# A change to a kernel

A Trainium2 kernel in raw Bass. Each change is traced through the code before it is run; then its result is given, and at the end why.

## The inputs

From the reference program:

~~~python
kernel_name = 'mk_cond_resid_d4_seqx_r4_8ca259'
~~~

The reference program's inputs, by name, type and shape:

~~~text
x: float32 [64, 64, 512]
itok_B_0_3: int32 [64]
itok_B_0_6: int32 [64]
itok_B_0_7: int32 [64]
itok_B_1_198: int32 [64]
L0_cond_W_base: float32 [512, 512]
L0_cond_Wt: float32 [512, 512]
L0_cond_A: float32 [4, 16, 512]
L0_cond_B_w: float32 [4, 512, 16]
L0_cond_Wp: float32 [512, 512]
L0_cond_scaling: float32 [4]
L1_cond_W: float32 [512, 512]
L1_cond_A: float32 [8, 16, 512]
L1_cond_Bm: float32 [8, 512, 16]
L1_cond_scalings: float32 [8]
L2_cond_weights: float32 [8, 64, 64]
L3_cond_weights: float32 [200, 64, 64]
~~~

## The kernel

This version passes the check below. Parts that the changes do not touch are left out, as marked.

~~~python
from contextlib import ExitStack
import concourse.bass as bass
from concourse import mybir
ALU = mybir.AluOpType
ACT = mybir.ActivationFunctionType
F32 = mybir.dt.float32
F32R = mybir.dt.float32r
I32 = mybir.dt.int32
PART = 128
BATCH = 64
SEQ = 64
D = 512
RANK = 16
E0 = 4
E1 = 8
E2 = 8
E3 = 200
KC = D // PART
PAIRS = BATCH * SEQ // PART
QUAD = 4
QUADS = PAIRS // QUAD
W3_FIRST = 12
W3_TURN = 4
CROSSED = 2
R0 = E0 * RANK
R1 = E1 * RANK
EF = E0 * E1
ZR = 4 * RANK
W2J = E2 * SEQ // PART
def wait(eng, sem, value):
    if not isinstance(value, int) or value > 0:
        eng.wait_ge(sem, value)
def build(nc, x, e0_ids, e1_ids, e2_ids, e3_ids, w_base, w_t, a0, b0, w_p, s0, w1, a1, b1, s1, w2, w3, out):
    ctx = ExitStack()
    with ctx:
        def sb(name, shape, dt=F32, of=ctx):
            return of.enter_context(nc.sbuf_tensor(name, shape, dt))
        def sem(name):
            return ctx.enter_context(nc.semaphore(name))
        v_table = nc.dram_tensor("v_table", [EF * RANK + R1, D], F32, kind="Internal").ap()
# ... lines 41 to 47 left out
        one = sb("one", [1, PART])
# ... lines 49 to 64 left out
        g01 = sb("g01", [PART, 2, KC, D], F32R)
        second = ExitStack()
        wb_sb = sb("wb_sb", [PART, KC, D], of=second)
        wt_sb = sb("wt_sb", [PART, KC, D], of=second)
        second.close()
        u_sel = [sb(f"u_sel{n}", [PART, KC, 2, ZR // 2]) for n in range(QUAD)]
# ... lines 71 to 73 left out
        third = ExitStack()
        wpT = sb("wpT", [PART, KC, D], of=third)
        third.close()
        yy = [sb(f"yy{u}", [PART, KC, 2, PART], F32R) for u in range(QUAD)]
        wb = sb("wb", [PART, 2, KC, D], F32R)
        g1 = sb("g1", [PART, 2, KC, D], F32R)
# ... lines 80 to 94 left out
        cross_sum = sb("cross_sum", [PART, R0])
        cross = sb("cross", [PART, 2, R0])
        v0g1_low = sb("v0g1_low", [R0, D])
        v0g1 = sb("v0g1", [PART, D])
# ... lines 99 to 109 left out
        y_ps = ctx.enter_context(nc.psum_tensor("y_ps", [PART, QUAD, D], F32))
        o_ps = [ctx.enter_context(nc.psum_tensor(f"o_ps{n}", [PART, D], F32)) for n in range(QUAD)]
        bank = [y_ps[:, 0, :], y_ps[:, 1, :], y_ps[:, 2, :], o_ps[2][:, :],
                o_ps[0][:, :], o_ps[1][:, :], y_ps[:, 3, :], o_ps[3][:, :]]
        ones_set = sem("ones_set")
        ident_set = sem("ident_set")
# ... lines 116 to 124 left out
        w3_in = [sem(f"w3_in{n}") for n in range(3)]
        w3_more = sem("w3_more")
        w1_plus, wb_plus = sem("w1_plus"), sem("wb_plus")
        b_scaled = sem("b_scaled")
        w3_plus = sem("w3_plus")
        setup_ps = sem("setup_ps")
        setup_act = sem("setup_act")
        setup_dve = sem("setup_dve")
        table_out = sem("table_out")
        iota_set, code_step, code_set, rows_set = sem("iota_set"), sem("code_step"), sem("code_set"), sem("rows_set")
        v_rows_set = sem("v_rows_set")
        w2_placed = sem("w2_placed")
        p_done, p_set = sem("p_done"), sem("p_set")
        x_in = [sem(f"x_in{h}") for h in range(2)]
        y_done, yh_set, yl_set = sem("y_done"), sem("yh_set"), sem("yl_set")
        yf_set = sem("yf_set")
        u_placed = sem("u_placed")
        z_done, z_set = sem("z_done"), sem("z_set")
        v_in = sem("v_in")
        v_done = sem("v_done")
        o_done, o_set, o_set_dve = sem("o_done"), sem("o_set"), sem("o_set_dve")
        o_out = [sem(f"o_out{h}") for h in range(2)]
        x_rows = x.rearrange("(n b) s d -> n (b s) d", b=2).rearrange("n p d -> p n d")
        out_rows = out.rearrange("(n b) s d -> n (b s) d", b=2).rearrange("n p d -> p n d")
        w3_flat = w3.rearrange("e c d -> (e c) d")
        ORDER = {"g1_0": 0, "g1_0d": 2, "g1_1": 1, "g1_2": 2, "g1_3": 6, "wpT_0": 0, "wpT_1": 1, "wpT_2": 2, "wpT_3": 6,
                 "a1T": 0, "a0T": 2, "w2T": 1, "vu": 6, "vuT": 0, "gu1T": 2, "v1": 1, "cross": 6,
                 "gu1": 2, "v0g1": 6,
                 "g01_0": 4, "g01_1": 5, "v_0": 1, "v_1": 2, "v_2": 0, "v_3": 6, "g01_2": 3, "g01_3": 7}
        ACT_STEPS = ["g1_0", "g1_0d", "g1_1", "wb_high_1", "g1_2", "g1_3", "wpT_0", "wb_high_2", "wpT_2", "a1T", "wb_high_3",
                     "vu", "v0T", "gu1T", "v1", "vuT", "gu1", "v0g1", "v0g1_both",
                     "g01_0", "g01_1", "g01_2", "g01_3"]
        DVE_STEPS = ["wb_high_0", "wb_high_0d", "wb_low_0", "g1_0", "g1_0d", "g1_1", "wb_low_1", "g1_2", "g1_3",
                     "wpT_1", "wb_low_2", "wpT_3", "a0T", "a1T", "w2T_0", "w2T", "wb_low_3",
                     "vuT", "cross_lows", "cross", "cross_even", "cross_odd", "v0g1",
                     "v_2", "v_1", "v_3", "v_0",
                     "g01_0", "g01_1", "g01_2", "g01_3"]
        ACT_DONE = {name: n + 1 for n, name in enumerate(ACT_STEPS)}
        DVE_DONE = {name: n + 1 for n, name in enumerate(DVE_STEPS)}
        place = {name: n for n, name in enumerate(ORDER)}
        def y_of(u):
            at = D // 2 * (u % 2)
            return y_ps[:, u // 2 * 2:u // 2 * 2 + 2, at:at + D // 2].rearrange("p b (k t) -> p b k t", k=KC)
        p_bank = y_ps[:, 1, 0:QUAD * SEQ]
        def crossed(i):
            return not isinstance(i, int) or i >= CROSSED
        def token_rows(i, u, b):
            at = SEQ * ((b + u) % 2 if crossed(i) else b)
            return slice(at, at + SEQ)
        last_halves = (o_ps[QUAD - 1][:, 0:D // 2], y_ps[:, 2, 0:D // 2])
        def y_count(i, u):
            return u + 1 if isinstance(i, int) and i == 0 else QUAD * i + (u + 2) % QUAD + 1
        def z_rows(u, b):
            at = SEQ // 2 * (2 * (u % 2) + (b + u // 2) % 2)
            return slice(at, at + SEQ // 2)
        def bank_of(name):
            return bank[ORDER[name]]
        block = ctx.enter_context(nc.Block())
        @block.sync
        def _(sp):
            w1_rows = w1.rearrange("(c p) (k d) -> p k c d", p=PART, d=PART)
            wb_rows = w_base.rearrange("(c p) d -> p c d", p=PART)
            wp_rows = w_p.rearrange("(c p) d -> p c d", p=PART)
            def load_wb(k):
                sp.dma_start(wb_sb[:, k, :], wb_rows[:, k, :]).then_inc(wb_in[k], 16)
            for k in range(KC):
                sp.dma_start(w1_sb[:, k, :, :], w1_rows[:, k, :, :]).then_inc(w1_in[k], 16)
                if k < 2:
                    load_wb(k)
            for h in range(2):
                sp.dma_start(wp_sb[:, 2 * h:2 * h + 2, :], wp_rows[:, 2 * h:2 * h + 2, :]).then_inc(wp_in[h], 16)
            load_wb(2)
            sp.dma_start(a1_sb[:, :], a1.rearrange("f r d -> (f r) d")).then_inc(a1_in, 16)
            sp.dma_start(a0_sb[:, :], a0.rearrange("e r d -> (e r) d")).then_inc(a0_in, 16)
# ... lines 199 to 205 left out
            def load(i, h):
                if isinstance(i, int) and i < 2:
                    wait(sp, y_done, 2 * i * (h + 1))
                else:
                    wait(sp, y_done, QUAD * (i - 1) + QUAD - 2 * h)
                sp.dma_start(x_raw[:, 2 * h:2 * h + 2, :],
                             x_rows[:, bass.ds(QUAD * i + 2 * h, 2), :]).then_inc(x_in[h], 16)
            def store_last(u):
                if u % 2 == 1 and u < QUAD - 1:
                    sp.wait_ge(o_set_dve, 2 * (QUADS - 1) + 1)
                else:
                    sp.wait_ge(o_set, 2 * (QUADS - 1) + (u + 1) // 2 + 1)
                sp.dma_start(out_rows[:, PAIRS - QUAD + u, :], o_sb[:, u, :]).then_inc(o_out[u // 2], 16)
            def store(i, h):
                sp.wait_ge(o_set, 2 * i + h + 1)
                sp.wait_ge(o_set_dve, 2 * i + h + 1)
                sp.dma_start(out_rows[:, bass.ds(QUAD * i + 2 * h, 2), :],
                             o_sb[:, 2 * h:2 * h + 2, :]).then_inc(o_out[h], 16)
# ... lines 224 to 235 left out
            store(0, 0)
            def turn(i, more=True):
                store(i - 1, 1)
                if more:
                    for h in (1, 0):
                        load(i + 2, h)
                store(i, 0)
            with sp.Fori(1, QUADS - 2) as i:
                turn(i)
            turn(QUADS - 2, more=False)
            store(QUADS - 2, 1)
            for u in range(QUAD - 1):
                store_last(u)
            for half in range(2):
                if half == 0:
                    sp.wait_ge(o_set_dve, 2 * QUADS)
                else:
                    sp.wait_ge(o_set, 2 * QUADS + 1)
                to = slice(D // 2 * half, D // 2 * half + D // 2)
                sp.dma_start(out_rows[:, PAIRS - 1, to], o_sb[:, QUAD - 1, to]).then_inc(o_out[1], 16)
            for h in range(2):
                sp.wait_ge(o_out[h], 16 * (QUADS - 1) + 32 + 16 * h)
        @block.gpsimd
        def _(pool):
# ... lines 260 to 270 left out
            def gather_w3(pairs):
                for j in pairs:
                    pool.indirect_dma_start(
                        out=w3_all[:, j, :], out_offset=None, in_=w3_flat,
                        in_offset=bass.IndirectOffsetOnAxis(ap=w3_rows[:, j:j + 1], axis=0)
                    ).then_inc(w3_in[min(j // QUAD, 2)] if j < W3_FIRST else w3_more, 16)
            def fetch_v(i):
                wait(pool, v_done, 2 * QUAD * i)
                for h in range(2):
                    pool.indirect_dma_start(
                        out=v_sel[:, h, :], out_offset=None, in_=v_table,
                        in_offset=bass.IndirectOffsetOnAxis(ap=v_rows[:, h, i:i + 1], axis=0)
                    ).then_inc(v_in, 16)
            def place_u(i, h):
                code = pool.value_load(ef_code2[0:1, bass.ds(QUAD // 2 * i + h, 1)], min_val=0, max_val=(E0 * E1) ** 4 - 1)
                for u in range(2):
                    for b in range(2):
                        at = 5 * (2 * u + b)
                        for part, e in ((0, (code >> at) & (E0 - 1)), (1, ((code >> (at + 2)) & (E1 - 1)) + E0)):
                            nc.gpsimd.tensor_copy(
                                u_sel[2 * h + u][:, :, b, RANK * part:RANK * part + RANK],
                                u_tab[:, :, bass.ds(e, 1), :].rearrange("p k a r -> p k (a r)")
                            ).then_inc(u_placed, 1)
            def plus_wb(k):
                pool.wait_ge(wb_in[k], 16)
                blk = wb_sb[:, k, PART * k:PART * k + PART]
                nc.gpsimd.tensor_tensor(blk, blk, ident[:, :], ALU.add).then_inc(wb_plus, 1)
# ... lines 298 to 314 left out
            def gather_turn(i):
                first = W3_FIRST + W3_TURN * i
                if first < PAIRS:
                    wait(pool, w3_more, 16 * W3_TURN * i)
                    gather_w3(range(first, first + W3_TURN))
            pool.wait_ge(z_done, 1)
# ... lines 321 to 337 left out
        def _(act):
            for n, t in enumerate((e0_ids, e1_ids, e2_ids, e3_ids)):
                act.dma_start(ids_row[:, n, :], t.partition_broadcast(1)).then_inc(ids_in, 16)
            def read(name, dst, src):
                act.wait_ge(setup_ps, place[name] + 1)
                nc.scalar.activation(dst, src, ACT.Copy).then_inc(setup_act, 1)
            def high(dst, src):
                nc.scalar.activation(dst, src, ACT.Copy).then_inc(setup_act, 1)
            def high_wb(k):
                act.wait_ge(wb_plus, k + 1)
                high(wb[:, 0, k, :], wb_sb[:, k, :])
            def read_g1(k):
                read(f"g1_{k}", g1[:, 0, k, :], bank_of(f"g1_{k}"))
            read("g1_0", g1[:, 0, 0, PART:], bank_of("g1_0")[:, PART:])
            read("g1_0d", g1[:, 0, 0, 0:PART], bank_of("g1_0d")[:, 0:PART])
            read_g1(1)
            high_wb(1)
            for k in range(2, KC):
                read_g1(k)
            read("wpT_0", wpT[:, 0, :], bank_of("wpT_0"))
            high_wb(2)
            read("wpT_2", wpT[:, 2, :], bank_of("wpT_2"))
            read("a1T", a1T[:, 0, :, :].rearrange("p k r -> p (k r)"), bank_of("a1T"))
            high_wb(3)
            read("vu", vu[:, :], bank_of("vu"))
            vuT = bank_of("vuT").rearrange("p (k m r) -> p k m r", k=KC, m=2)
            read("vuT", v0T[:, :, 0, :], vuT[:, :, 0, :])
            read("gu1T", gu1T[:, :], bank_of("gu1T"))
            read("v1", v1[:, :].rearrange("p (n s) -> p s n", s=KC),
                 bank_of("v1").rearrange("p (s n) -> p s n", s=KC))
            act.wait_ge(setup_dve, DVE_DONE["vuT"])
            read("vuT", u_tab[:, :, 0:E0, :].rearrange("p k e r -> p k (e r)"), vuT[:, :, 1, :])
            read("gu1", u_tab[:, :, E0:, :].rearrange("p k f r -> p k (f r)"),
                 bank_of("gu1").rearrange("p (k r) -> p k r", k=KC))
            def high_y(i, u):
                act.wait_ge(yf_set, y_count(i, u))
                wait(act, o_done, QUAD * (i - 1) + u + 1)
                nc.scalar.activation(yy[u][:, :, 0, :], y_all[u][:, :, :], ACT.Copy).then_inc(yh_set, 1)
            def copy_p(i):
                act.wait_ge(p_done, 2 * QUAD * (i + 1))
                wait(act, y_done, QUAD * i)
                if crossed(i):
                    nc.scalar.activation(p_now[:, :, :].rearrange("p (v w) d -> p w v d", w=2),
                                         y_ps[:, 1:3, 0:2 * SEQ].rearrange("p w (v d) -> p w v d", d=SEQ),
                                         ACT.Copy).then_inc(p_set, 1)
                else:
                    nc.scalar.activation(p_now[:, :, :], p_bank.rearrange("p (n d) -> p n d", d=SEQ),
                                         ACT.Copy).then_inc(p_set, 1)
            def copy_half_z(h):
                act.wait_ge(z_done, h + 1)
                nc.scalar.activation(z[:, h, :], y_ps[:, 0, SEQ * h:SEQ * h + SEQ], ACT.Copy).then_inc(z_set, 1)
            def copy_z(i, bank):
                act.wait_ge(z_done, i + 2)
                act.wait_ge(v_done, 2 * QUAD * i)
                nc.scalar.activation(z[:, :, :], bank[:, 0:2 * SEQ].rearrange("p (h t) -> p h t", h=2),
                                     ACT.Copy).then_inc(z_set, 1)
            def copy_out(i, u, by=None):
                if by is None:
                    act.wait_ge(o_done, QUAD * i + u + 1)
                else:
                    act.wait_ge(v_done, by)
                wait(act, o_out[u // 2], 16 * i)
                nc.scalar.activation(o_sb[:, u, :], o_ps[u][:, :], ACT.Copy).then_inc(o_set, 1)
            def turn(i, more=True):
                if more:
                    copy_p(i + 1)
                high_y(i, 3)
                copy_z(i, o_ps[0] if more else y_ps[:, 0, :])
                if more:
                    high_y(i + 1, 0)
                    copy_out(i, 0)
                    high_y(i + 1, 1)
                    copy_out(i, 2)
                    high_y(i + 1, 2)
            copy_p(0)
            read("v0g1", v0g1_low[:, :], bank_of("v0g1")[R0:, :])
            act.wait_ge(setup_dve, DVE_DONE["v0g1"])
            high(v0g1[R0:, :], v0g1[0:R0, :])
            def read_g01(k):
                read(f"g01_{k}", g01[:, 0, k, :], bank_of(f"g01_{k}"))
            high_y(0, 0)
            for k in range(2):
                read_g01(k)
            high_y(0, 1)
            for k in range(2, KC):
                read_g01(k)
            copy_half_z(0)
            copy_p(1)
            for u in range(2, QUAD):
                high_y(0, u)
            copy_half_z(1)
            for u in range(3):
                high_y(1, u)
            for u in (0, 2):
                copy_out(0, u, by=2 * QUAD)
            turn(1)
            with act.Fori(2, QUADS - 1) as i:
                turn(i)
            turn(QUADS - 1, more=False)
            copy_out(QUADS - 1, 0, by=2 * QUAD * QUADS)
            copy_out(QUADS - 1, 2)
            act.wait_ge(o_done, PAIRS + 1)
            act.wait_ge(o_out[1], 16 * (QUADS - 1))
            nc.scalar.activation(o_sb[:, QUAD - 1, D // 2:], last_halves[1], ACT.Copy).then_inc(o_set, 1)
        @block.vector
        def _(dve):
            def link(ins):
                steps[0] += 1
                ins.then_inc(code_step, 1)
                dve.wait_ge(code_step, steps[0])
            steps = [0]
            def find_w3_rows():
                dve.wait_ge(iota_set, 1)
                for b in range(2):
                    half = slice(SEQ * b, SEQ * b + SEQ)
                    plain = QUAD * CROSSED
                    link(nc.vector.tensor_scalar(lane64[half, :], lane[half, :], float(-SEQ * b), None, ALU.add))
                    link(nc.vector.scalar_tensor_tensor(
                        out=w3_rows[half, 0:plain], in0=ids[half, 3, 0:2 * plain].rearrange("p (j b) -> p b j", b=2)[:, b],
                        scalar=float(SEQ), in1=lane64[half, 0:plain], op0=ALU.mult, op1=ALU.add))
                    step = 3 - 2 * b
                    last = nc.vector.scalar_tensor_tensor(
                        out=w3_rows[half, plain:].rearrange("p (i c) -> p c i", c=2),
                        in0=ids[half, 3, 2 * plain:].rearrange("p (i c) -> p c i", c=4)[:, b:b + step + 1:step],
                        scalar=float(SEQ), in1=lane64[half, plain:].rearrange("p (i c) -> p c i", c=2),
                        op0=ALU.mult, op1=ALU.add)
                    if b == 0:
                        link(last)
                last.then_inc(rows_set, 1)
            def find_row_shift():
                dve.wait_ge(iota_set, 1)
                even = owner[:, :].rearrange("p (j two) -> p two j", two=2)[:, 0]
                link(nc.vector.tensor_tensor(is_e2[:, :], even[:, 0:2], even[:, 2:4], ALU.add))
                link(nc.vector.tensor_tensor(is_e[:, :], is_e2[:, 0:1], is_e2[:, 1:2], ALU.add))
                for g in range(4):
                    rows = slice(2 * RANK * g, 2 * RANK * g + 2 * RANK)
                    link(nc.vector.scalar_tensor_tensor(
                        out=row_shift[rows, :], in0=is_e[rows, :], scalar=float(RANK - EF * RANK), in1=lane[rows, 0:1],
                        op0=ALU.mult, op1=ALU.add))
                    link(nc.vector.tensor_scalar(row_shift[rows, :], row_shift[rows, :],
                                                 float(EF * RANK - RANK - 2 * RANK * g), None, ALU.add))
            def find_v_rows():
                dve.wait_ge(ids_set, 1)
# ... lines 481 to 485 left out
                for g in range(4):
                    rows = slice(2 * RANK * g, 2 * RANK * g + 2 * RANK)
                    step = 5 - 2 * (g % 2)
                    pick = ef_ids[rows, 2, :].rearrange("p (i c) -> p c i", i=QUADS)[:, g:g + step + 1:step]
# ... lines 490 to 493 left out
            def scale(n, b_in, b_sb, b_by, s_sb):
                dve.wait_ge(b_in, 32)
                nc.vector.tensor_tensor(b_by[:, :, :, :].rearrange("p s e r -> p e s r"), b_sb[:, :, :, :],
                                        s_sb[:, :].unsqueeze(2).unsqueeze(3).to_broadcast([PART, n, KC, RANK]),
                                        ALU.mult).then_inc(b_scaled, 1)
            def read(name, dst, src, in1, op):
                dve.wait_ge(setup_ps, place[name] + 1)
                nc.vector.tensor_tensor(dst, src, in1, op).then_inc(setup_dve, 1)
            def low(dst, src, high, ready):
                dve.wait_ge(setup_act, ACT_DONE[ready])
                nc.vector.tensor_tensor(dst, src, high.bitcast(F32), ALU.subtract).then_inc(setup_dve, 1)
            def read_low(name, dst, src, high):
                dve.wait_ge(setup_act, ACT_DONE[name])
                read(name, dst, src, high.bitcast(F32), ALU.subtract)
            def low_wb(k):
                if k == 0:
                    dve.wait_ge(setup_dve, DVE_DONE["wb_high_0d"])
                    nc.vector.tensor_tensor(wb[:, 1, 0, :], wb_sb[:, 0, :], wb[:, 0, 0, :].bitcast(F32),
                                            ALU.subtract).then_inc(setup_dve, 1)
                else:
                    low(wb[:, 1, k, :], wb_sb[:, k, :], wb[:, 0, k, :], f"wb_high_{k}")
            def low_g1(k):
                read_low(f"g1_{k}", g1[:, 1, k, :], bank_of(f"g1_{k}"), g1[:, 0, k, :])
# ... lines 517 to 519 left out
            for b in range(2):
                half = slice(SEQ * b, SEQ * b + SEQ)
                nc.vector.tensor_copy(ident2[half, :], ident[half, half]).then_inc(ident2_set, 1)
            find_row_shift()
            dve.wait_ge(wb_in[0], 16)
# ... lines 525 to 548 left out
            for to in (code_part[:, 1, 0:BATCH // 2], code_part[:, 2, 0:BATCH // 4], g_code[:, :]):
                two = src.rearrange("p (j b) -> p b j", b=2)
                last = nc.vector.scalar_tensor_tensor(out=to, in0=two[:, 1], scalar=step_of, in1=two[:, 0],
                                                      op0=ALU.mult, op1=ALU.add)
                src, step_of = to, step_of * step_of
# ... lines 554 to 557 left out
            def copy(name, dst, src):
                dve.wait_ge(setup_ps, place[name] + 1)
                nc.vector.tensor_copy(dst, src).then_inc(setup_dve, 1)
            copy("wpT_1", wpT[:, 1, :], bank_of("wpT_1"))
            low_wb(2)
            copy("wpT_3", wpT[:, 3, :], bank_of("wpT_3"))
            scale(E0, b0_in, b0_sb, b0_now, s0_sb)
            copy("a0T", a0T[:, :, :].rearrange("p k r -> p (k r)"), bank_of("a0T")[:, 0:KC * R0])
            read_low("a1T", a1T[:, 1, :, :].rearrange("p k r -> p (k r)"), bank_of("a1T"),
                     a1T[:, 0, :, :].rearrange("p k r -> p (k r)"))
            w2_bank = bank_of("w2T")[0:SEQ, :].rearrange("p (j g a) -> p g a j", j=W2J, g=E2)
            eye = ident[0:SEQ, 0:SEQ].rearrange("p (a j) -> p a j", j=W2J).unsqueeze(1).to_broadcast([SEQ, E2, SEQ // W2J, W2J])
            for b in range(2):
                read("w2T", w2T[SEQ * b:SEQ * b + SEQ, :, :].rearrange("p g (a j) -> p g a j", j=W2J), w2_bank, eye, ALU.add)
            low_wb(3)
            def copy_y(i, u):
                dve.wait_ge(y_done, QUAD * i + (QUAD if (u >= 2) == (isinstance(i, int) and i == 0) else 2))
                wait(dve, z_done, u // 2 + 1 if isinstance(i, int) and i == 1 else i + 1 if not isinstance(i, int) or i > 1 else 0)
                wait(dve, yl_set, QUAD * (i - 1) + u + 1)
                nc.vector.tensor_copy(y_all[u][:, :, :].rearrange("p k (b t) -> p b k t", b=2),
                                      y_of(u)).then_inc(yf_set, 1)
            def low_y(i, u):
                dve.wait_ge(yh_set, QUAD * i + u + 1)
                wait(dve, o_done, QUAD * (i - 1) + u + 1)
                nc.vector.tensor_tensor(yy[u][:, :, 1, :], y_all[u][:, :, :],
                                        yy[u][:, :, 0, :].bitcast(F32), ALU.subtract).then_inc(yl_set, 1)
            def add_w3(i, to=w3_now):
                if isinstance(i, int) and i < 3:
                    dve.wait_ge(w3_in[i], 16 * QUAD if i < 2 else 16 * (W3_FIRST - 2 * QUAD))
                else:
                    dve.wait_ge(w3_more, 16 * W3_TURN * (i - 2))
                if to is w3_now:
                    wait(dve, p_done, 2 * QUAD * i)
                nc.vector.tensor_tensor(to[:, :, :], w3_all[:, bass.ds(QUAD * i, QUAD), :], ident2[:, :].unsqueeze(1).to_broadcast([PART, QUAD, SEQ]),
                                        ALU.add).then_inc(w3_plus, 1)
            def load_g(i):
                return dve.value_load(g_code[0:1, bass.ds(i, 1)], min_val=0, max_val=E2 ** (2 * QUAD) - 1)
            def place_w2(i, to=w2_sel, code=None, pairs=range(QUAD)):
                if to is w2_sel:
                    wait(dve, p_done, 2 * QUAD * i)
                if code is None:
                    code = load_g(i)
                for u in pairs:
                    for b in range(2):
                        g = (code >> (3 * (2 * u + b))) & (E2 - 1)
                        rows = token_rows(i, u, b)
                        nc.vector.tensor_copy(to[rows, u, :],
                                              w2T[rows, bass.ds(g, 1), :].rearrange("p a c -> p (a c)")
                                              ).then_inc(w2_placed, 1)
            def copy_out(i, u, by=None):
                if by is None:
                    dve.wait_ge(o_done, QUAD * i + u + 1)
                else:
                    dve.wait_ge(v_done, by)
                wait(dve, o_out[u // 2], 16 * i)
                nc.vector.tensor_copy(o_sb[:, u, :], o_ps[u][:, :]).then_inc(o_set_dve, 1)
            def turn(i, ahead=True, more=True):
                copy_out(i - 1, 3)
                low_y(i, 3)
                if more:
                    for u in (2, 3, 0, 1):
                        copy_y(i + 1, u)
                if ahead:
                    place_w2(i + 2)
                    add_w3(i + 2)
                if more:
                    low_y(i + 1, 0)
                    copy_out(i, 1)
                    low_y(i + 1, 1)
                    low_y(i + 1, 2)
            dve.wait_ge(setup_dve, DVE_DONE["w2T"])
            dve.wait_ge(code_set, 1)
            scale(E1, b1_in, b1_sb, b1_by, s1_sb)
            place_w2(0)
            next_code = load_g(1)
            place_w2(1, w2_next, next_code, range(0, 2))
            dve.wait_ge(setup_act, ACT_DONE["v0T"])
            vuT = bank_of("vuT").rearrange("p (k m r) -> p k m r", k=KC, m=2)
            read("vuT", v0T[:, :, 1, :], vuT[:, :, 0, :], v0T[:, :, 0, :].bitcast(F32), ALU.subtract)
            dve.wait_ge(ident2_set, 2)
            add_w3(0)
            place_w2(1, w2_next, next_code, range(2, QUAD))
            copy("cross", cross_sum[:, :], bank_of("cross")[:, R0:2 * R0])
            dve.wait_ge(setup_dve, DVE_DONE["cross_lows"])
            read("cross", cross_sum[:, :], bank_of("cross")[:, 0:R0], cross_sum[:, :], ALU.add)
            dve.wait_ge(setup_dve, DVE_DONE["cross"])
            nc.vector.tensor_tensor(cross[:, 0, :], cross_sum[:, :], is_e[:, :].to_broadcast([PART, R0]),
                                    ALU.mult).then_inc(setup_dve, 1)
            dve.wait_ge(setup_dve, DVE_DONE["cross_even"])
            nc.vector.tensor_tensor(cross[:, 1, :], cross_sum[:, :], cross[:, 0, :],
                                    ALU.subtract).then_inc(setup_dve, 1)
            add_w3(1, w3_next)
# ... lines 650 to 652 left out
            for u in range(2):
                copy_y(0, u)
            low_y(0, 0)
            dve.wait_ge(setup_act, ACT_DONE["v0g1_both"])
            for g in (2, 1, 3, 0):
                read(f"v_{g}", v_tab[:, g, :], bank_of(f"v_{g}"), v0g1[:, :], ALU.add)
            def low_g01(t):
                read_low(f"g01_{t}", g01[:, 1, t, :], bank_of(f"g01_{t}"), g01[:, 0, t, :])
            for k in range(KC):
                low_g01(k)
            low_y(0, 1)
            for u in range(2, QUAD):
                copy_y(0, u)
            for u in range(2, QUAD):
                low_y(0, u)
            place_w2(2)
            for u in (2, 3, 0, 1):
                copy_y(1, u)
            add_w3(2)
            for u in range(3):
                low_y(1, u)
            copy_out(0, 1, by=2 * QUAD)
            turn(1)
            with dve.Fori(2, QUADS - 2) as i:
                turn(i)
            turn(QUADS - 2, ahead=False)
            turn(QUADS - 1, ahead=False, more=False)
            copy_out(QUADS - 1, 1)
            dve.wait_ge(o_done, PAIRS)
            dve.wait_ge(o_out[1], 16 * (QUADS - 1))
            nc.vector.tensor_copy(o_sb[:, QUAD - 1, 0:D // 2], last_halves[0]).then_inc(o_set_dve, 1)
        @block.tensor
        def _(pe):
            def free_bank(name):
                last = None
                for before in list(ORDER)[:place[name]]:
                    if ORDER[before] == ORDER[name]:
                        last = before
                if last in ACT_DONE:
                    pe.wait_ge(setup_act, ACT_DONE[last])
                if last in DVE_DONE:
                    pe.wait_ge(setup_dve, DVE_DONE[last])
            def mm(dst, lhsT, rhs, start, stop):
                return nc.tensor.matmul(dst, lhsT, rhs, start=start, stop=stop)
            def gu1T_part(chunks):
                for k in chunks:
                    for a, b in ((0, 0), (0, 1), (1, 0)):
                        last = mm(bank_of("gu1T"), a1T[:, a, k, :], wb[:, b, k, :],
                                  k == 0 and a == b == 0, k == KC - 1 and a == 1)
                return last
            def flip(name, src, chunks, rows=PART):
                for k in range(chunks):
                    last = nc.tensor.transpose(bank_of(name)[:, rows * k:rows * k + rows],
                                               src[:, PART * k:PART * k + PART], ident[0:rows, 0:rows])
                last.then_inc(setup_ps, 1)
            def g01_part(k, t, parts):
                for a, b in parts:
                    last = mm(bank_of(f"g01_{t}"), wb[:, a, k, PART * t:PART * t + PART], g1[:, b, k, :],
                              k == 0 and a == b == 0, k == KC - 1 and a == 1)
                return last
            def g01_high():
                pe.wait_ge(setup_act, ACT_DONE["g1_0d"])
                pe.wait_ge(setup_dve, DVE_DONE["wb_high_0"])
                for t in (1, 2, 3, 0):
                    if t == 0:
                        pe.wait_ge(setup_dve, DVE_DONE["wb_high_0d"])
                    g01_part(0, t, ((0, 0),))
            def g01_step(k, blocks=range(KC)):
                pe.wait_ge(setup_dve, max(DVE_DONE["g1_0d" if k == 0 else f"g1_{k}"], DVE_DONE[f"wb_low_{k}"]))
                for t in blocks:
                    last = g01_part(k, t, ((0, 1), (1, 0)) if k == 0 else ((0, 0), (0, 1), (1, 0)))
                    if k == KC - 1:
                        last.then_inc(setup_ps, 1)
            def keep_warm(count):
                for _ in range(count):
                    nc.tensor.transpose(o_ps[3][:, 0:PART], ident[:, :], ident[:, :])
            pe.wait_ge(ident_set, 1)
            keep_warm(9)
            def flip_w1(k):
                pe.wait_ge(w1_plus, k + 1)
                for c in range(KC):
                    last = nc.tensor.transpose(bank_of(f"g1_{k}")[:, PART * c:PART * c + PART],
                                               w1_sb[:, k, c, :], ident[:, :])
                last.then_inc(setup_ps, 1)
# ... lines 737 to 746 left out
            pe.wait_ge(ids_f_set, 2)
            mm(y_ps[:, 3, 0:4 * BATCH], ones_row[:, :], ids_f[:, :, :].rearrange("p n b -> p (n b)"),
               True, True).then_inc(ids_spread, 1)
            flip_w1(2)
            g01_step(1)
# ... lines 752 to 809 left out
            def token_ready(i):
                pe.wait_ge(w2_placed, 2 * QUAD * (i + 1))
                pe.wait_ge(w3_plus, i + 1)
            def token_mix(i):
                w2_of, w3_of = (w2_next, w3_next) if isinstance(i, int) and i == 1 else (w2_sel, w3_now)
                for u in range(QUAD):
                    for b in range(2):
                        rows, to = token_rows(i, u, b), slice(SEQ * b, SEQ * b + SEQ)
                        out_p = (y_ps[to, 1 + u % 2, SEQ * (u // 2):SEQ * (u // 2) + SEQ] if crossed(i)
                                 else p_bank[to, SEQ * u:SEQ * u + SEQ])
                        mm(out_p, w2_of[rows, u, :], w3_of[rows, u, :], True, True).then_inc(p_done, 1)
            def mix_ready(i, h):
                pe.wait_ge(x_in[h], 16 * (i + 1))
                pe.wait_ge(p_set, i + 1)
            def mix(h):
                for u in range(2 * h, 2 * h + 2):
                    for k in range(KC):
                        for half in range(2):
                            to = slice(SEQ * half, SEQ * half + SEQ)
                            col = D // 2 * (u % 2) + SEQ * k
                            d = PART * k + SEQ * half
                            for b in range(2):
                                rows = slice(SEQ * b, SEQ * b + SEQ)
                                last = mm(y_ps[to, 2 * h + b, col:col + SEQ], x_raw[rows, u, d:d + SEQ], p_now[rows, u, :],
                                          True, True)
                    last.then_inc(y_done, 1)
            def apply(i, u, first=False, behind_v=False, ready=None):
                pe.wait_ge(yl_set, QUAD * i + u + 1)
                for k in range(KC):
                    if first:
                        pe.wait_ge(setup_dve, DVE_DONE[f"g01_{k}"])
                    mm(o_ps[u][:, :], yy[u][:, k, 0, :], g01[:, 0, k, :], k == 0 and not behind_v, False)
                    mm(o_ps[u][:, :], yy[u][:, k, 0, :], g01[:, 1, k, :], False, False)
                    if k == KC - 1 and ready is not None:
                        ready()
                    last = mm(o_ps[u][:, :], yy[u][:, k, 1, :], g01[:, 0, k, :], False, behind_v and k == KC - 1)
                last.then_inc(o_done, 1)
            def v_ready(i):
                pe.wait_ge(z_set, i + 2)
                pe.wait_ge(v_in, 16 * 2 * (i + 1))
                wait(pe, o_set, 2 * i)
                wait(pe, o_set_dve, 2 * i)
            def add_v(opened, whole=QUAD):
                for u in range(QUAD):
                    for b in range(2):
                        rows, to = z_rows(u, b), slice(SEQ * b, SEQ * b + SEQ)
                        if u >= whole:
                            mm(last_halves[0][to, :], z[rows, u // 2, :], v_sel[rows, u // 2, 0:D // 2], True, False)
                            mm(last_halves[1][to, :], z[rows, u // 2, :], v_sel[rows, u // 2, D // 2:], True, False).then_inc(v_done, 1)
                            continue
                        mm(o_ps[u][to, :], z[rows, u // 2, :], v_sel[rows, u // 2, :],
                           u >= opened, u < opened).then_inc(v_done, 1)
            def place_ready(i):
                pe.wait_ge(u_placed, 4 * QUAD * (i + 1))
            def next_ready(i):
                pe.wait_ge(yf_set, QUAD * i + QUAD)
                token_ready(i + 1)
            def reduce(bank, h, ready=None):
                for k in range(KC):
                    if k == KC - 1 and ready is not None:
                        ready()
                    for u in range(2 * h, 2 * h + 2):
                        for b in range(2):
                            done = mm(bank[z_rows(u, b), SEQ * h:SEQ * h + SEQ], u_sel[u][:, k, b, :],
                                      y_all[u][:, k, SEQ * b:SEQ * b + SEQ], k == 0, k == KC - 1)
                return done
            def burst(i):
                token_mix(i + 1)
                place_ready(i)
                for h in range(2):
                    pe.wait_ge(x_in[h], 16 * (i + 2))
                pe.wait_ge(o_set, 2 * i - 1)
                reduce(o_ps[0], 0)
                reduce(o_ps[0], 1, lambda: pe.wait_ge(p_set, i + 2)).then_inc(z_done, 1)
                mix(1)
                mix(0)
                v_ready(i)
                add_v(0)
            def outputs(i, ready=None):
                for u in range(QUAD):
                    apply(i, u, behind_v=True, ready=ready if u == QUAD - 1 else None)
            pe.wait_ge(setup_act, ACT_DONE["v1"])
            token_ready(0)
            token_mix(0)
            free_bank("v0g1")
            pe.wait_ge(setup_dve, DVE_DONE["g1_3"])
            for k in range(KC):
                both = (0, v0T[:, k, :, :].rearrange("p h r -> p (h r)"), PART)
                high = (1, v0T[:, k, 0, :], R0)
                for b, lhsT, n in ((high, both) if k == KC - 1 else (both, high)):
                    last = mm(bank_of("v0g1")[0:n, :], lhsT, g1[:, b, k, :], k == 0 and b == 0, k == KC - 1 and b == 0)
            last.then_inc(setup_ps, 1)
            pe.wait_ge(setup_act, ACT_DONE["gu1"])
            mix_ready(0, 0)
            mix(0)
            g01_step(3, range(0, 2))
            pe.wait_ge(yf_set, 2)
            pe.wait_ge(setup_dve, DVE_DONE["cross_odd"])
            for g in range(E1 // 2):
                free_bank(f"v_{g}")
            for g in range(E1 // 2):
                rows = slice(2 * RANK * g, 2 * RANK * g + 2 * RANK)
                mm(bank_of(f"v_{g}"), cross[rows, :, :].rearrange("p f r -> p (f r)"), v1[rows, :],
                   True, True).then_inc(setup_ps, 1)
            g01_step(3, range(2, KC))
            pe.wait_ge(u_placed, 4 * 2)
# ... lines 916 to 923 left out
            for u in range(2):
                apply(0, u, first=True)
            pe.wait_ge(yf_set, QUAD)
            place_ready(0)
# ... lines 928 to 933 left out
            mix(0)
            apply(0, 2, first=True)
            v_ready(0)
            add_v(3)
            apply(0, 3, behind_v=True, ready=lambda: next_ready(1))
            burst(1)
            with pe.Fori(1, QUADS - 2) as i:
# ... lines 941 to 947 left out
            pe.wait_ge(o_set, 2 * (QUADS - 1))
            apply(QUADS - 1, 0)
            v_ready(QUADS - 1)
            add_v(1, whole=QUAD - 1)
            for u in range(1, QUAD - 1):
                apply(QUADS - 1, u, behind_v=True)
            pe.wait_ge(yl_set, PAIRS)
            for half in range(2):
                to = slice(D // 2 * half, D // 2 * half + D // 2)
                for k in range(KC):
                    for a, g in ((0, 0), (0, 1), (1, 0)):
                        last = mm(last_halves[half], yy[QUAD - 1][:, k, a, :], g01[:, g, k, to],
                                  False, k == KC - 1 and a == 1)
                last.then_inc(o_done, 1)
_INS = ['x', 'itok_B_0_3', 'itok_B_0_6', 'itok_B_0_7', 'itok_B_1_198',
        'L0_cond_W_base', 'L0_cond_Wt', 'L0_cond_A', 'L0_cond_B_w', 'L0_cond_Wp', 'L0_cond_scaling',
        'L1_cond_W', 'L1_cond_A', 'L1_cond_Bm', 'L1_cond_scalings', 'L2_cond_weights', 'L3_cond_weights']
def kernel(**inputs):
# ... lines 966 to 971 left out
    for name in _INS:
        a = _np.ascontiguousarray(inputs[name])
        arrays[f"in_{name}_dram"] = a
        args.append(nc.dram_tensor(f"in_{name}_dram", a.shape, _mybir.dt.from_np(a.dtype), kind="ExternalInput").ap())
    args.append(nc.dram_tensor("out_dram", (BATCH, SEQ, D), F32, kind="ExternalOutput").ap())
# ... lines 977 to 980 left out
~~~

## The check

Each version is built for the chip and then run in the instruction-level simulator with its race detector on. The run must end, and the outputs must be finite and agree with the reference within bounds. A version can fail by a data race, a semaphore race, a deadlock, NaN or inf, wrong values, a read of memory that it has not written, or a refusal by the build. The simulator fills memory that was never written with NaN and refuses most reads of bytes that still belong to an earlier tile.

## Change 1, to the kernel above

~~~diff
--- before.py
+++ after.py
@@ -885,9 +885,24 @@
                 mix(0)
                 v_ready(i)
                 add_v(0)
+            def apply_two(i, h, ready=None):
+                two = (2 * h, 2 * h + 1)
+                for u in two:
+                    pe.wait_ge(yl_set, QUAD * i + u + 1)
+                for k in range(KC):
+                    for a, g in ((0, 0), (0, 1), (1, 0)):
+                        closes = k == KC - 1 and a == 1
+                        if closes and ready is not None:
+                            ready()
+                        for cross in range(2):
+                            for half in range(2):
+                                u, of = two[(half + cross) % 2], slice(SEQ * half, SEQ * half + SEQ)
+                                last = mm(o_ps[u][:, :], yy[u][of, k, a, :], g01[of, g, k, :], False, closes and cross == 1)
+                                if closes and cross == 1:
+                                    last.then_inc(o_done, 1)
             def outputs(i, ready=None):
-                for u in range(QUAD):
-                    apply(i, u, behind_v=True, ready=ready if u == QUAD - 1 else None)
+                for h in range(2):
+                    apply_two(i, h, ready=ready if h == 1 else None)
             pe.wait_ge(setup_act, ACT_DONE["v1"])
             token_ready(0)
             token_mix(0)
~~~

### Trace

1. The diff has one hunk, in the tensor block.
 - It adds `apply_two(i, h, ready)`. This waits on `yl_set` for both pairs of a half, then issues matmuls with 64-row operands `yy[u][of, k, a, :]` and `g01[of, g, k, :]` into `o_ps[u][:, :]`. It increments `o_done` on two closing matmuls.
 - `outputs` now calls `apply_two(i, 0)` and `apply_two(i, 1, ready)` in place of four `apply` calls.
 - Touched: PSUM banks `o_ps[0..3]`, SBUF `yy` and `g01`, semaphores `yl_set` (waited) and `o_done` (incremented). No allocation changes. The calls to `outputs` lie in partly left-out lines (941-947). The printed structure is `burst(1)` before `pe.Fori(1, QUADS - 2)`, with QUADS = 32/4 = 8.

2. Operand legality and sums.
 - `of` is rows 0:64 or 64:128 for both operands, so the start partitions agree and are 0 or 64. M is 128 and N is 512, which fills exactly one bank.
 - For one (k, a, g), the four matmuls in order are:
 - A: u = two[0], rows 0:64
 - B: u = two[1], rows 64:128
 - C: u = two[1], rows 0:64
 - D: u = two[0], rows 64:128
 - Each bank gets both halves of the contraction, so K = 128 is covered for all three products and four chunks. That is 12 products × 2 halves per bank.
 - All have start False, as `behind_v=True` gave before. The banks are opened by `add_v(0)`, where `u >= opened` gives start True for every u. Arithmetic is complete, and the space sums are unchanged.

3. Does waiting for two `yl_set` counts before h = 0 stall for ever? At i = 2 the waits are 9 and 10.
 - The vector turn for i = 1 issues `low_y(2, 0)`, `copy_out(1, 1)`, `low_y(2, 1)`. The middle one needs `o_done` 6, which belongs to outputs(1), already behind.
 - For h = 1 the waits are 11 and 12. `low_y(2, 3)` is in turn(2), after `copy_out(1, 3)`, which needs `o_done` 8, again from outputs(1).
 - No cycle here.

4. Does the moved `ready()` stall?
 - It now runs before the closing product of both u = 2 and u = 3, so `o_done` 4i+3 no longer precedes it. `next_ready(i + 1)` would need `yf_set` 4(i+1)+4, `w2_placed` 8(i+3) and `w3_plus` i+3.
 - In the vector `turn(i)`, `copy_y(i + 1, u)`, `place_w2(i + 2)` and `add_w3(i + 2)` all come after `low_y(i, 3)` and before `low_y(i + 1, 0)`. Their waits are on `y_done`, `z_done`, `yl_set` up to 4i+4, `p_done` and `w3_more`. None asks for `o_done` above 4i.
 - `ready()` runs only once, since only one (a, g) with a == 1 occurs at k = 3.
 - The printed lines show no deadlock.

5. Which matmul carries which `o_done` count?
 - The increment sits on `closes and cross == 1`. With cross = 1 and half = 0, `u = two[(0 + 1) % 2]`, that is two[1]. With cross = 1 and half = 1, `u = two[(1 + 1) % 2]`, that is two[0].
 - So for h = 0 the count 4i+1 is posted by C, the last write of `o_ps[1]`. The count 4i+2 is posted by D, the last write of `o_ps[0]`. For h = 1, 4i+3 means `o_ps[3]` is finished and 4i+4 means `o_ps[2]` is.
 - Readers use the old meaning: `act.wait_ge(o_done, QUAD * i + u + 1)`.

6. Can the scalar engine read `o_ps[0]` while D is still to write it?
 - For i = 2, `copy_out(2, 0)` waits for `o_done` >= 9. That count comes from C. D, `mm(o_ps[0], yy[0][64:128, 3, 1, :], ...)`, is issued after C, and C's completion says nothing of D.
 - Does another wait on the scalar queue cover it? Before it in `turn(2)` stand `copy_p(3)`, `high_y(2, 3)`, `copy_z(2)` and `high_y(3, 0)`.
 - `high_y(3, 0)` waits for `o_done` 9 as well, and for `yf_set` y_count(3, 0) = 15. The `copy_y` that posts this depends on `mix` of burst(2), before outputs(2).
 - `wait(act, o_out[0], 32)` concerns earlier stores. Nothing names 10.
 - D's write of `o_ps[0]` and the read of `o_ps[0]` are therefore unordered, in the same bank and all quadrants. The Trainium skill's PSUM page says that a TensorE write and a ScalarE read on one bank and quadrant at once collide, with no arbitration by the hardware.

7. The same holds for the other half: `copy_out(2, 2)` waits for 11, posted by the last write of `o_ps[3]`, while `o_ps[2]` still awaits its D. `copy_out(i, 1)` waits for 4i+2 and the vector `copy_out(i, 3)` for 4i+4, so both come after the pair has closed. Those two are sound.

8. Is `yy` also affected?
 - `low_y(3, 0)` waits for `o_done` 9 and writes `yy[0][:, :, 1, :]`; D reads `yy[0][64:128, 3, 1, :]`. The `yh_set` wait adds only `high_y(3, 0)`, gated by 9. This pair is unordered too.
 - `high_y` writes slot 0, whose readers precede C in issue order; the skill has matmuls completing in program order, so that write is covered.

9. Do the row tiles collide among themselves?
 - B (rows 64:128) and C (rows 0:64) are neighbours, both into all quadrants of `o_ps[two[1]]`. C has to follow A on its own rows but shares none with B. D of one product and A of the next repeat this on two[0].
 - The Trainium skill's PSUM page states that different row tiles may not write one bank at the same time and that software must order them; from different row tiles into one bank × quadrant it measured an error or wrong sums. No wait lies between B and C.
 - The passing `mix` gives each row half its own bank (`2 * h + b`), and `add_v` gives each row tile its own quadrants, so neither meets this.

10. Weighing.
 - The arithmetic and the progress of the queues hold. Two kinds of unordered access do not: row tiles sharing a bank within the first product of outputs(1), and the swapped `o_done` order that lets the scalar engine read `o_ps[0]` and `o_ps[2]` ahead of their last accumulation.
 - The second is a missing order on every schedule, even if for `o_ps[0]` D usually lands in time because `high_y` sits between. Wrong values would come only from a lost interval, so the forecast is a data race, PSUM conflict included.

Verdict before the run: it fails with a data race (chance of passing: 4 in 100).

### Result

The version failed with a data race.

~~~text
PsumBankConflict: PSUM bank conflict (core 0): PE WRITE(o_ps1) and the earlier PE WRITE(o_ps1) both use PSUM bank 5, partitions 0-31, and nothing orders them: the earlier instruction is PE instruction #503 and engine PE is only synchronized with PE instructions through #429. PSUM collision: two Tensor Engine matmuls from different row tiles (stationary operands at SBUF partitions 64 and 0, tiling mode 64x128) write the same PSUM bank quadrant (partitions 0-127 and 0-127) without ordering. The PE array runs different row tiles of one tiling mode concurrently; on trn2 this is NRT error 1004 (PSUM_COLLISION) at 4 or more fp32 columns per matmul and silently wrong sums at 1-2 columns.
Prior Instruction I-3736 :  PE Matmult out=[dt.float32@o_ps1_set:[[512, 128], [1, 512]]] in=[dt.float32r@g01_set+262144:[[4096, 64], [1, 512]], dt.float32r@yy1_set+65536:[[1024, 64], [1, 128]]] start_tensor_calc=False stop_tensor_calc=False tile_size=(64, 128) tile_position=(64, 0) 
Current Instruction I-3737 :  PE Matmult out=[dt.float32@o_ps1_set:[[512, 128], [1, 512]]] in=[dt.float32r@g01_set:[[4096, 64], [1, 512]], dt.float32r@yy1_set:[[1024, 64], [1, 128]]] start_tensor_calc=False stop_tensor_calc=False tile_size=(64, 128) tile_position=(0, 0) 
~~~

## Trying a fix

Step 9 found it: I-3736 is B (SBUF partition 64) and I-3737 is C (partition 0), both writing `o_ps1`, bank 5, at h = 0. The patch keeps the 64-row tiles but orders each pair's swap, and also mends the swapped `o_done` counts of steps 5 to 8.

~~~diff
--- before.py
+++ after.py
@@ -144,4 +144,5 @@
         v_done = sem("v_done")
         o_done, o_set, o_set_dve = sem("o_done"), sem("o_set"), sem("o_set_dve")
+        o_turned = sem("o_turned")
         o_out = [sem(f"o_out{h}") for h in range(2)]
         x_rows = x.rearrange("(n b) s d -> n (b s) d", b=2).rearrange("n p d -> p n d")
@@ -890,15 +891,18 @@
                 for u in two:
                     pe.wait_ge(yl_set, QUAD * i + u + 1)
-                for k in range(KC):
-                    for a, g in ((0, 0), (0, 1), (1, 0)):
-                        closes = k == KC - 1 and a == 1
-                        if closes and ready is not None:
-                            ready()
-                        for cross in range(2):
-                            for half in range(2):
-                                u, of = two[(half + cross) % 2], slice(SEQ * half, SEQ * half + SEQ)
+                for cross in range(2):
+                    if cross == 1:
+                        pe.wait_ge(o_turned, QUAD * i + 2 * h - 2)
+                    for k in range(KC):
+                        for a, g in ((0, 0), (0, 1), (1, 0)):
+                            closes = k == KC - 1 and a == 1
+                            if closes and cross == 1 and ready is not None:
+                                ready()
+                            for n in range(2):
+                                u, half = two[n], (n + cross) % 2
+                                of = slice(SEQ * half, SEQ * half + SEQ)
                                 last = mm(o_ps[u][:, :], yy[u][of, k, a, :], g01[of, g, k, :], False, closes and cross == 1)
-                                if closes and cross == 1:
-                                    last.then_inc(o_done, 1)
+                                if closes:
+                                    last.then_inc(o_done if cross == 1 else o_turned, 1)
             def outputs(i, ready=None):
                 for h in range(2):
~~~

Within a pass each bank meets one row tile; before the swap the tensor queue waits for both closing matmuls. `two[0]` now posts `o_done` first, so readers of 4i+1 and 4i+3 are covered. The new count, 4i+2h-2, gives 2 at i = 1, h = 0, and assumes that `outputs` runs once for each i from 1, which is likely but rests on left-out lines. The 24 products per bank remain. A pass is likely. Chance of passing: 84 in 100.

The patched version passed the check.

The run confirms that the patched lines meet no reported conflict and end with right values; it was not run on a chip. The patch cures the fault: one wait per pair orders the tile swap. The two passes of a pair cannot overlap; within a pass the two row tiles, each on its own bank, stay unordered. The restored `o_done` order passed with it but no run tested it alone. The count 4i+2h-2 rests on a guess at left-out calls of `outputs`, which the forecast marks as likely.

## Why change 1 failed

Row tiles of one tiling mode may run concurrently, so PE issue order does not keep two of them from writing one bank quadrant at the same time; the rule is in the PSUM page and in the message. Before the change, `apply` used all 128 rows in each matmul, so it put no two row tiles into one bank quadrant. A chip would meet the same fault: with 512 columns, page and message both give error 1004 (not run on a chip).

The trace in hindsight. The forecast before the run was right. Step 9 decided it, naming the reported pair of the first product. Steps 4 and 6 lean on the left-out loop body for the order of `burst` and `outputs`, and for which `next_ready` is passed. The result settles the row-tile doubt. It does not test the swapped `o_done` order of steps 5 to 8, since the run stopped earlier. The patched version posts `two[0]` first again, so readers such as `copy_out(i, 0)` and `low_y` keep their old counts.

To carry over. When matmuls run in row tiles, list for each PSUM bank which row tile writes it in issue order. Wherever the row tile changes within a bank and quadrant in one tiling mode, require that a semaphore wait, direct or through another engine, or an explicit drain puts the later write after the completion of the earlier one. Also recheck which bank each completion count now stands for.
